# A change to a kernel

A Trainium2 kernel in Tile. Each change is traced through the code before it is run; then its result is given, and at the end why.

## The inputs

The reference program's inputs, by name, type and shape:

~~~text
x: float32 [8, 512, 2048]
ctx_4096: float32 [8, 512, 2048]
mask_Bx1x4096_ff1: float32 [8, 1, 2048]
g_xattn: float32 [1]
g_ffn: float32 [1]
L0_xattn_Wq: float32 [256, 512]
L0_xattn_bq: float32 [256]
L0_xattn_Wk: float32 [256, 512]
L0_xattn_bk: float32 [256]
L0_xattn_Wv: float32 [256, 512]
L0_xattn_bv: float32 [256]
L0_xattn_Wo: float32 [512, 256]
L0_xattn_bo: float32 [512]
L0_ffn_router_weight: float32 [64, 2048]
L0_ffn_router_bias: float32 [64]
L0_ffn_expert_bias: float32 [64, 2048]
~~~

## The kernel

This version passes the check below. Parts that the changes do not touch are left out, as marked.

~~~python
import math
from contextlib import ExitStack
import concourse.bass as bass
import concourse.tile as tile
from concourse import mybir
from concourse.masks import make_identity
from concourse._compat import with_exitstack
F32 = mybir.dt.float32
BF16 = mybir.dt.bfloat16
AF = mybir.ActivationFunctionType
ALU = mybir.AluOpType
AX = mybir.AxisListType
PSUM = bass.MemoryType.PSUM
P = 128
EPS = 1e-5
NEG = -1e9
def bf16_terms(value, n):
    import ml_dtypes
    terms = []
    for _ in range(n):
        t = float(ml_dtypes.bfloat16(value))
        terms.append(t)
# ... lines 23 to 46 left out
):
    nc = tc.nc
    B, D, S = x.shape
    DK = wqT.shape[1]
    E = eb.shape[0]
    H = 8
    DH = DK // H
    W = P
    NM = D // P
    NE = DK // P
    HR = P // DH
    CW = 512
    NCH = S // CW
    NPP = 2
    HW = NPP * W
    NH = CW // HW
    NK = S // P
    KC = CW // P
    NC = B * NCH
    NG = NC * NH
    SPB = NCH * NH
    SW = 512
    scale = 1.0 / math.sqrt(DH)
    const = ctx.enter_context(tc.tile_pool(name="const", bufs=1))
    work = ctx.enter_context(tc.tile_pool(name="work", bufs=2))
    small = ctx.enter_context(tc.tile_pool(name="small", bufs=2))
    ps_sc = ctx.enter_context(tc.tile_pool(name="ps_sc", bufs=1, space=PSUM))
    ps_tr = ctx.enter_context(tc.tile_pool(name="ps_tr", bufs=2, space=PSUM))
    ps_mm = ctx.enter_context(tc.tile_pool(name="ps_mm", bufs=2, space=PSUM))
    ctx.enter_context(tc.manual_schedule())
    def columns(ch):
        return slice((ch % NCH) * CW, (ch % NCH + 1) * CW)
    def rows_of(t, b, cs):
        return t[b, :, cs].rearrange("(m p) s -> p m s", p=P)
    raw, xn, cxs, mks, xr = {}, {}, {}, {}, {}
    def load_raw(b, i):
        m, j = i // (S // SW), i % (S // SW)
        t = work.tile([P, SW], F32, tag="raw", name=f"raw_{b}_{i}")
        nc.sync.dma_start(t, x[b, m * P : (m + 1) * P, j * SW : (j + 1) * SW])
        raw[b, i] = t
    def load_xn(ch):
        t = work.tile([P, NM, CW], F32, tag="xn", name=f"xn_{ch}")
        nc.sync.dma_start(t, rows_of(x, ch // NCH, columns(ch)))
        xn[ch] = t
    def load_cx(ch, h, queue=nc.sync):
        t = work.tile([P, NM, HW], F32, tag="cx", name=f"cx_{ch}_{h}")
        s0 = (ch % NCH) * CW + h * HW
        queue.dma_start(t, rows_of(c, ch // NCH, slice(s0, s0 + HW)))
        cxs[ch, h] = t
    def load_mask(ch):
        t = work.tile([P, CW], F32, tag="mk", name=f"mk_{ch}", bufs=4)
        nc.sync.dma_start(t, masks[ch // NCH, :, columns(ch)].to_broadcast([P, CW]))
        mks[ch] = t
    def load_xr(ch, queue=nc.sync):
        t = work.tile([P, NM, CW], F32, tag="xr", name=f"xr_{ch}", bufs=6)
        queue.dma_start(t, rows_of(x, ch // NCH, columns(ch)))
        xr[ch] = t
    wv_sb = const.tile([P, NM, DK], F32, name="wv_sb")
    wq_sb = const.tile([P, NM, DK], F32, name="wq_sb")
    wk_sb = const.tile([P, NM, DK], F32, name="wk_sb")
    wo_sb = const.tile([P, NE, D], F32, name="wo_sb")
    rw_sb = const.tile([P, NK, E], F32, name="rw_sb")
    eb_sb = const.tile([2 * E, S], F32, name="eb_sb")
    bv_sb = const.tile([P, DK], F32, name="bv_sb")
    rb_sb = const.tile([P, E], F32, name="rb_sb")
    bq_sb = const.tile([P, NE], F32, name="bq_sb")
    bk_sb = const.tile([P, NE], F32, name="bk_sb")
    bo_sb = const.tile([P, NM], F32, name="bo_sb")
    gates = const.tile([P, 2], F32, name="gates")
    for j in range(NCH):
        xr[j] = work.tile([P, NM, CW], F32, tag="xr", name=f"xr_{j}", bufs=6)
# ... lines 118 to 145 left out
    ident = const.tile([P, P], F32, name="ident")
    make_identity(nc, ident)
    ident2 = const.tile([P, E], F32, name="ident2")
    for i in range(2):
        nc.vector.tensor_copy(
            ident2[i * E : (i + 1) * E, :], ident[i * E : (i + 1) * E, i * E : (i + 1) * E]
        )
    ones = const.tile([P, P], F32, name="ones")
    nc.vector.memset(ones, 1.0)
    negw = const.tile([P, P], BF16, name="negw")
    nc.vector.memset(negw, 0.0)
    terms = bf16_terms(NEG, 3)
# ... lines 158 to 160 left out
    d1, d2 = slice(0, NM // 2), slice(NM // 2, NM)
    ws = [const.tile([P, NM // 2, DK], F32, name=f"ws{i}") for i in (1, 2, 4)]
# ... lines 163 to 171 left out
    half = const.tile([P, NM], F32, name="half")
    nc.vector.memset(half, -0.5)
    tgates = const.tile([P, 2], F32, name="tgates")
    rwsum = const.tile([P, E], F32, name="rwsum")
    spare = const.tile([P, 1], F32, name="spare")
    def table_of_exps():
        nc.scalar.activation(spare, half[:, 0:1], AF.Exp)
    st1, ln1, st2, lns, nmrs = {}, {}, {}, {}, {}
    def aggregate(st, n, name, m0=0, m1=NM):
        if name not in lns:
            lns[name] = (
                small.tile([P, NM, 2], F32, tag="mv", name=f"mv{name}", bufs=4),
                small.tile([P, NM], F32, tag="var", name=f"v{name}"),
                small.tile([P, NM], F32, tag="rstd", name=f"rs{name}", bufs=4),
                small.tile([P, NM], F32, tag="newton", name=f"y{name}"),
                small.tile([P, NM], F32, tag="nmean", name=f"nmean{name}", bufs=4),
            )
        mv, v, r = lns[name][:3]
        ms = slice(m0, m1)
        for m in range(m0, m1):
            nc.vector.bn_aggr(mv[:, m, :], st[:, m, :n, :])
        nc.vector.tensor_scalar(v[:, ms], mv[:, ms, 1], EPS, None, ALU.add)
        nc.gpsimd.tensor_tensor(r[:, ms], v[:, ms], half[:, ms], ALU.pow)
    def refine(name, m0=0, m1=NM):
        mv, v, r, y, nmean = lns[name]
        ms = slice(m0, m1)
        nc.vector.tensor_tensor(y[:, ms], r[:, ms], r[:, ms], ALU.mult)
        nc.vector.tensor_tensor(y[:, ms], y[:, ms], v[:, ms], ALU.mult)
        nc.vector.tensor_scalar(y[:, ms], y[:, ms], -0.5, 1.5, ALU.mult, ALU.add)
        nc.vector.tensor_tensor(r[:, ms], r[:, ms], y[:, ms], ALU.mult)
        nc.vector.tensor_scalar(nmean[:, ms], mv[:, ms, 0], -1.0, None, ALU.mult)
        if m1 == NM:
            del lns[name]
        return nmean, r
    def statistics(b, m, piece, x_):
        if b not in st1:
            st1[b] = small.tile([P, NM, S // 512, 6], F32, tag="st1", name=f"st1_{b}")
        nc.vector.bn_stats(st1[b][:, m, piece, :], x_)
    def stats_x(b, i):
        per = S // SW
        m, j = i // per, i % per
        t = raw.pop((b, i))
        for k in range(SW // 512):
            statistics(b, m, j * (SW // 512) + k, t[:, k * 512 : (k + 1) * 512])
    def norm(ch, ms=range(NM), engines=None):
        nmean, rs = ln1[ch // NCH]
        if ch // NCH not in nmrs and not engines:
            nmr = small.tile([P, NM], F32, tag="nmr", name=f"nmr_{ch}")
            nc.vector.tensor_tensor(nmr, nmean, rs, ALU.mult)
            nmrs[ch // NCH] = nmr
        source = xr[ch] if ch < NCH else xn[ch]
        if ch not in xn:
            xn[ch] = work.tile([P, NM, CW], F32, tag="xn", name=f"xn_{ch}")
        for m in ms:
            e = engines[m % 2] if engines else nc.scalar
            if e is nc.scalar:
                e.activation(
                    xn[ch][:, m, :], source[:, m, :], AF.Identity,
                    bias=nmrs[ch // NCH][:, m : m + 1], scale=rs[:, m : m + 1],
                )
                continue
            e.tensor_scalar(
                xn[ch][:, m, :], source[:, m, :], nmean[:, m : m + 1], rs[:, m : m + 1],
                ALU.add, ALU.mult,
            )
    xts = {}
    c1, c2 = slice(0, CW // 2), slice(CW // 2, CW)
    def sums_of_x(ch, k):
        b11, b12 = xn[ch][:, d1, c1], xn[ch][:, d1, c2]
        b21, b22 = xn[ch][:, d2, c1], xn[ch][:, d2, c2]
        if k == 0:
            xts[ch] = work.tile([P, 3, NM // 2, CW // 2], F32, tag="xt", name=f"xt_{ch}", bufs=1)
        t2, t3, t4 = (xts[ch][:, i, :, :] for i in range(3))
        if k == 0:
            nc.gpsimd.tensor_tensor(t3, b22, b12, ALU.subtract)
        elif k == 1:
            nc.gpsimd.tensor_tensor(t2, t3, b11, ALU.add)
        else:
            nc.gpsimd.tensor_tensor(b12, b12, b11, ALU.subtract)
            nc.gpsimd.tensor_tensor(t4, t2, b21, ALU.subtract)
    qss, kss, vTs, m01s, mnegs = {}, {}, {}, {}, {}
    def mask(ch):
        m01 = work.tile([P, CW], F32, tag="m01", name=f"m01_{ch}", bufs=1)
        nc.vector.tensor_scalar(m01, mks[ch], 0.0, scale, ALU.is_gt, ALU.mult)
        mneg = work.tile([P, CW], BF16, tag="mneg", name=f"mneg_{ch}")
        nc.vector.tensor_scalar(mneg, m01, 0.0, None, ALU.is_equal)
        m01s[ch], mnegs[ch] = m01, mneg
        qss[ch] = work.tile([P, NE, CW], F32, tag="qs", name=f"qs_{ch}")
        kss[ch] = work.tile([P, NE, CW], F32, tag="ks", name=f"ks_{ch}")
    late = []
    def product(shape, name, r=None):
        if late:
            late.append(late.pop(0))
            r = late[0]
        if r is not None:
            return ps_sc.tile(shape, F32, tag=f"sc{r}", name=name)
        return ps_mm.tile(shape, F32, tag="mm", name=name)
    def first_queries_and_keys():
        parts = [(w, e, product([P, CW], f"pf_{i}_{e}", NE * i + e))
                 for i, w in enumerate((wq_sb, wk_sb)) for e in range(NE)]
        for m0 in range(0, NM, 2):
            for i, (w, e, pt) in enumerate(parts):
                for m in (m0, m0 + 1):
                    nc.tensor.matmul(
                        pt, w[:, m, e * P : (e + 1) * P], xn[0][:, m, :],
                        start=(m == 0), stop=(m == NM - 1),
                    )
                if m0 == 0:
                    continue
                if i < NE:
                    nc.scalar.activation(
                        qss[0][:, e, :], pt, AF.Identity, bias=bq_sb[:, e : e + 1]
                    )
                else:
                    nc.vector.scalar_tensor_tensor(
                        kss[0][:, e, :], pt, bk_sb[:, e : e + 1], m01s[0], ALU.add, ALU.mult
                    )
            yield
    def queries_and_keys(ch, e, between):
        es = slice(e * P, (e + 1) * P)
        x_, t_ = xn[ch], xts[ch]
        q, k = qss[ch][:, e, :], kss[ch][:, e, :]
        bq_, bk_, m01 = bq_sb[:, e : e + 1], bk_sb[:, e : e + 1], m01s[ch]
        s1, s5, u2, u4 = (
            work.tile([P, CW // 2], F32, tag=t, name=f"{t}_{ch}_{e}", bufs=1)
            for t in ("s1", "s5", "u2", "u4")
        )
        banks = [product([P, 2, CW // 2], f"qk_{ch}_{e}_0")]
        def block(i, w_, xb):
            out_ = banks[i // 2][:, i % 2, :]
            for j in range(NM // 2):
                nc.tensor.matmul(
                    out_, w_[:, j, es], xb[:, j, :], start=(j == 0), stop=(j == NM // 2 - 1)
                )
            return out_
        p1 = block(0, w11, x_[:, d1, c1])
        p6 = block(1, ws2, t_[:, 0, :, :])
# ... lines 309 to 311 left out
        p2 = block(2, w12, x_[:, d2, c1])
        p5 = block(3, ws1, x_[:, d1, c2])
# ... lines 314 to 318 left out
        p7 = block(4, w21, t_[:, 1, :, :])
        p3 = block(5, ws4, x_[:, d2, c2])
        u3 = work.tile([P, CW // 2], F32, tag="s1", name=f"u3_{ch}_{e}", bufs=1)
        nc.vector.scalar_tensor_tensor(u3, p7, bq_, u2, ALU.add, ALU.add)
        nc.gpsimd.tensor_tensor(q[:, c2], u3, s5, ALU.add)
        nc.vector.scalar_tensor_tensor(k[:, c2], p3, bk_, u4, ALU.add, ALU.add)
        between(1)
        banks.append(product([P, 2, CW // 2], f"qk_{ch}_{e}_3"))
        p4 = block(6, w22, t_[:, 2, :, :])
        nc.vector.tensor_tensor(q[:, c1], p4, u3, ALU.add)
        nc.vector.tensor_tensor(k, k, m01, ALU.mult)
    pvs = {}
    def values(ch, h, i, r=None):
        if (ch, h) not in pvs:
            pvs[ch, h] = product([P, NPP, DK], f"pv_{ch}_{h}", r)
        cx, pv = cxs[ch, h], pvs[ch, h]
        for m in range(NM):
            nc.tensor.matmul(
                pv[:, i, :], cx[:, m, i * W : (i + 1) * W], wv_sb[:, m, :],
                start=(m == 0), stop=(m == NM - 1),
            )
    def values_out(ch, h):
        pv = pvs.pop((ch, h))
        del cxs[ch, h]
        vT = work.tile([P, NPP, DK], F32, tag="vT", name=f"vT_{ch}_{h}", bufs=4)
        nc.vector.tensor_tensor(vT, pv, bv_sb[:, None, :].to_broadcast([P, NPP, DK]), ALU.add)
        vTs[ch, h] = vT
    pairs = {}
    def scores(g):
        ch, h = g // NH, g % NH
        sc = [ps_sc.tile([P, NPP, NE, W], F32, tag=f"sc{r}", name=f"sc_{g}_{r}") for r in range(HR)]
        rows = [slice(r * DH, (r + 1) * DH) for r in range(HR)]
        bias = mnegs[ch][:, h * HW : (h + 1) * HW].rearrange("p (a w) -> p a w", w=W)
        for r in range(HR):
            nc.tensor.matmul(
                sc[r], negw[rows[r], :],
                bias[rows[r], :, None, :].to_broadcast([DH, NPP, NE, W]),
                start=True, stop=False,
            )
        for i in range(NPP):
            ws = slice(h * HW + i * W, h * HW + (i + 1) * W)
            for e in range(NE):
                for r in range(HR):
                    nc.tensor.matmul(
                        sc[r][:, i, e, :], qss[ch][rows[r], e, ws], kss[ch][rows[r], e, ws],
                        start=False, stop=(i == NPP - 1 and e == NE - 1),
                    )
        nmx = small.tile([P, HR, NPP, NE], F32, tag="nmx", name=f"nmx_{g}")
        at = [work.tile([P, H, W], F32, tag="at", name=f"at_{g}_{i}", bufs=4) for i in range(NPP)]
        rsum = small.tile([P, NPP, H], F32, tag="rsum", name=f"rsum_{g}")
        pairs[g] = {"sc": sc, "nmx": nmx, "at": at, "rsum": rsum, "atT": {}}
    def maxima(g, rs):
        p = pairs[g]
        for r in rs:
            nc.vector.tensor_reduce(p["nmx"][:, r, :, :], p["sc"][r], AX.X, ALU.max, negate=True)
    def exps(g, q):
        p = pairs[g]
        i = q // 2
        for r in (2 * (q % 2), 2 * (q % 2) + 1):
            for e in range(NE):
                h = e * HR + r
                nc.scalar.activation(
                    p["at"][i][:, h, :], p["sc"][r][:, i, e, :], AF.Exp,
                    bias=p["nmx"][:, r, i, e : e + 1], accum_out=p["rsum"][:, i, h : h + 1],
                )
    def divide(g, i, engine=None):
        p = pairs[g]
        rs = p["rsum"][:, i, :]
        nc.vector.reciprocal(rs, rs)
        (engine or nc.gpsimd).tensor_tensor(
            p["at"][i], p["at"][i], rs[:, :, None].to_broadcast([P, H, W]), ALU.mult
        )
    os_ = {}
    def turn(g, k):
        p = pairs[g]
        i, e = k // NE, k % NE
        if e == 0:
            p["atT"][i] = work.tile([P, H, W], F32, tag="atT", name=f"atT_{g}_{i}")
        pt = ps_tr.tile([P, HR, W], F32, tag="tr", name=f"pt_{g}_{k}")
        for r in range(HR):
            nc.tensor.transpose(pt[:, r, :], p["at"][i][:, e * HR + r, :], ident)
        p["pt"] = pt
    def turned(g, k):
        p = pairs[g]
        i, e = k // NE, k % NE
        nc.scalar.copy(p["atT"][i][:, e * HR : (e + 1) * HR, :], p.pop("pt"))
    def weigh(g):
        p = pairs[g]
        ch, hf = g // NH, g % NH
        if late:
            pa = product([P, NE, NPP, W], f"pa_{g}")
        else:
            pa = ps_tr.tile([P, NE, NPP, W], F32, tag="tr", name=f"pa_{g}")
        for i in range(NPP):
            for h in range(H):
                e, r = h // HR, h % HR
                nc.tensor.matmul(
                    pa[r * DH : (r + 1) * DH, e, i, :], vTs[ch, hf][:, i, h * DH : (h + 1) * DH],
                    p["atT"][i][:, h, :], start=True, stop=True,
                )
        p["pa"] = pa
    def weighed(g):
        ch, hf = g // NH, g % NH
        if hf == 0:
            os_[ch] = work.tile([P, NE, CW], F32, tag="o", name=f"o_{ch}")
        nc.scalar.copy(
            os_[ch][:, :, hf * HW : (hf + 1) * HW],
            pairs[g]["pa"].rearrange("p e i w -> p e (i w)"),
        )
        del pairs[g], vTs[ch, hf]
    x1T, lgT, pos, pls = {}, {}, {}, {}
    whole = slice(0, CW)
    halves = [slice(i * HW, (i + 1) * HW) for i in range(NH)]
    def gelu(ch, cs=whole):
        o = os_[ch][:, :, cs]
        nc.scalar.activation(o, o, AF.Gelu)
    def attend(ch, m, cs=whole, r=None):
        po = product([P, CW], f"po_{ch}_{m}_{cs.start}", r)
        for e in range(NE):
            nc.tensor.matmul(
                po[:, cs], wo_sb[:, e, m * P : (m + 1) * P], os_[ch][:, e, cs],
                start=(e == 0), stop=(e == NE - 1),
            )
        xc = xr[ch][:, m, cs]
        t = work.tile([P, CW], F32, tag="x1T", name=f"t_{ch}_{m}_{cs.start}", bufs=4)
        nc.vector.scalar_tensor_tensor(
            t[:, cs], po[:, cs], bo_sb[:, m : m + 1], mks[ch][:, cs], ALU.add, ALU.mult
        )
        nc.gpsimd.tensor_tensor(xc, t[:, cs], xc, ALU.add)
    st2n = {}
    def statistics2(ch, m, cs=whole):
        b = ch // NCH
        if b not in st2:
            st2[b] = small.tile([P, NM, NCH + 1, 6], F32, tag="st2", name=f"st2_{b}")
        n = st2n.get((b, m), 0)
        st2n[b, m] = n + 1
        nc.vector.bn_stats(st2[b][:, m, n, :], xr[ch][:, m, cs])
    def turn_x(ch, k):
        px = ps_tr.tile([P, NM, P], F32, tag="tr", name=f"px_{ch}_{k}")
        for m in range(NM):
            nc.tensor.transpose(px[:, m, :], xr[ch][:, m, k * P : (k + 1) * P], ident)
        t = work.tile([P, NM, P], F32, tag="x1T", name=f"x1T_{ch}_{k}", bufs=4)
        nc.scalar.copy(t, px)
        x1T[ch, k] = t
    def logits(ch):
        pl = product([P, D], f"pl_{ch}")
        for k in range(KC):
            rows = slice((k % 2) * E, (k % 2 + 1) * E)
            nc.tensor.matmul(
                pl[rows, :], rw_sb[:, (ch % NCH) * KC + k, :],
                x1T.pop((ch, k)).rearrange("p m d -> p (m d)"),
                start=(k < 2), stop=(k >= KC - 2),
            )
        pls[ch] = pl
    def logits_out(ch):
        b = ch // NCH
        pl = pls.pop(ch)
        if ch % NCH == 0:
            lgT[b] = work.tile([P, D], F32, tag="lgT", name=f"lgT_{b}", bufs=1)
            nc.vector.tensor_copy(lgT[b], pl)
        else:
            nc.vector.tensor_tensor(lgT[b], pl, lgT[b], ALU.add)
    experts = {}
    def gather(b):
        pg = ps_tr.tile([P, NM, E], F32, tag="tr", name=f"pg_{b}")
# ... lines 484 to 488 left out
        lg = small.tile([P, NM, E], F32, tag="lg", name=f"lg_{b}", bufs=1)
        nc.scalar.copy(lg, pg)
        experts[b]["lg"] = lg
    def choose(b):
        t = experts[b]
        lg, rs, nmean = t["lg"], t["rs"], t["nmean"]
        for m in range(NM):
            nc.vector.scalar_tensor_tensor(
                lg[:, m, :], rwsum, nmean[:, m : m + 1], lg[:, m, :], ALU.mult, ALU.add
            )
        for m in range(NM):
            nc.vector.scalar_tensor_tensor(
                lg[:, m, :], lg[:, m, :], rs[:, m : m + 1], rb_sb, ALU.mult, ALU.add
            )
        nm = small.tile([P, NM], F32, tag="nm", name=f"nm_{b}")
        nc.vector.tensor_reduce(nm, lg, AX.X, ALU.max, negate=True)
        es = small.tile([P, NM], F32, tag="es", name=f"es_{b}")
        t.update(es=es, nm=nm)
    def choose_exps(b):
        t = experts[b]
        lg, es, nm = t["lg"], t["es"], t["nm"]
        for m in range(NM):
            nc.scalar.activation(
                lg[:, m, :], lg[:, m, :], AF.Exp, bias=nm[:, m : m + 1],
                accum_out=es[:, m : m + 1],
            )
    def select(b):
        t = experts[b]
        lg, es = t["lg"], t["es"]
        nc.vector.reciprocal(es, es)
        nc.vector.tensor_tensor(lg, lg, es[:, :, None].to_broadcast([P, NM, E]), ALU.mult)
        top = small.tile([P, NM, 8], F32, tag="top", name=f"top_{b}")
        rest = small.tile([P, NM, E], F32, tag="rest", name=f"rest_{b}", bufs=1)
        for m in range(NM):
            nc.vector.max(top[:, m, :], lg[:, m, :])
        for m in range(NM):
            nc.vector.match_replace(rest[:, m, :], top[:, m, :], lg[:, m, :], 0.0)
        nc.vector.tensor_tensor(rest, lg, rest, ALU.subtract)
        a = small.tile([P, NM], F32, tag="xa", name=f"xa_{b}")
        d = small.tile([P, NM], F32, tag="xd", name=f"xd_{b}")
        nc.vector.tensor_reduce(a, top, AX.X, ALU.add)
        nc.vector.tensor_tensor(a, a, t["rs"], ALU.mult)
        nc.vector.tensor_scalar_mul(a, a, tgates[:, 1:2])
        nc.vector.tensor_tensor(d, a, t["nmean"], ALU.mult)
        nc.vector.tensor_scalar(a, a, 1.0, None, ALU.add)
        t.update(a=a, d=d, rest=rest)
    def turn_weights(b):
        t = experts[b]
        rest = t.pop("rest")
        wT = small.tile([P, NM // 2, P], F32, tag="wT", name=f"wT_{b}", bufs=1)
        pw = product([P, NM // 2, P], f"pw_{b}", None if late else 1)
        for mp in range(NM // 2):
            nc.tensor.transpose(
                pw[:, mp, :], rest[:, 2 * mp : 2 * mp + 2, :].rearrange("p m e -> p (m e)"), ident
            )
        nc.scalar.copy(wT, pw)
        t["wT"] = wT
    def scale_x(b, k, on_act=False):
        t = experts[b]
        j, mp = k // 2, k % 2
        for m in (2 * mp, 2 * mp + 1):
            xc = xr[b * NCH + j][:, m, :]
            a, d = t["a"][:, m : m + 1], t["d"][:, m : m + 1]
            if on_act:
                nc.scalar.activation(xc, xc, AF.Identity, bias=d, scale=a)
            else:
                nc.gpsimd.tensor_scalar(xc, xc, a, d, ALU.mult, ALU.add)
    def mix(b, k):
        t = experts[b]
        j, mp = k // 2, k % 2
        ch, js = b * NCH + j, slice(j * CW, (j + 1) * CW)
        pb = []
        for i in range(2):
            rows = slice(i * E, (i + 1) * E)
            pt = product([P, CW], f"pb_{b}_{k}_{i}")
            nc.tensor.matmul(pt, t["wT"][rows, mp, :], eb_sb[rows, js], start=True, stop=True)
            pb.append(pt)
        for i in range(2):
            xc = xr[ch][:, 2 * mp + i, :]
            nc.vector.tensor_tensor(xc, pb[i], xc, ALU.add)
        nc.sync.dma_start(
            rows_of(out, b, columns(ch))[:, 2 * mp : 2 * mp + 2, :],
            xr[ch][:, 2 * mp : 2 * mp + 2, :],
        )
        if mp == 1:
            del xr[ch]
    def first_statistics(m0):
        for m in (m0, m0 + 1):
# ... lines 577 to 588 left out
    pvs[1, 0] = ps_tr.tile([P, NPP, DK], F32, tag="tr", name="pv_1_0")
# ... lines 590 to 611 left out
    nc.vector.tensor_scalar_mul(bo_sb, bo_sb, tgates[:, 0:1])
    load_mask(1)
    NPIECE = NM * S // SW
    queue = [(b, i) for b in range(1, B) for i in range(NPIECE)]
    for i in range(2):
        load_raw(*queue.pop(0))
    def router_sums():
        pr = ps_tr.tile([P, E], F32, tag="tr", name="pr")
        for k in range(NK):
            nc.tensor.matmul(pr, ones, rw_sb[:, k, :], start=(k == 0), stop=(k == NK - 1))
        nc.scalar.copy(rwsum, pr)
    LAG = 12
    PER = NPIECE // SPB
    last = NC - 1
    pieces_left = [(b, i) for b in range(1, B) for i in range(NPIECE)]
    for g in range(NG - NH):
        ch, h = g // NH, g % NH
        even = h == 0
        nxt = ch + 1
        g1 = g - 1 if g >= 1 else None
        g2 = g - 2 if g >= 2 else None
        n_pieces = [4, 4, 4, 2, 2][g] if g < 5 else PER
        pieces = [pieces_left.pop(0) for _ in range(n_pieces) if pieces_left]
        mb, mk = (g - LAG) // SPB, (g - LAG) % SPB
        steps = [mk] if mb >= 0 else []
        xch = ch - 2 if even and ch >= 2 else None
        lch = ch - 2 if not even and ch >= 2 else None
        pch = ch - 1 if not even and ch >= 1 else None
        vals = [] if (nxt, h) == (1, 0) or nxt == last else [(nxt, h)]
        b4 = ch // NCH - 1
        fin = g % SPB if b4 >= 0 else None
        def turn_(k):
            if g1 is not None:
                turn(g1, k)
                turned(g1, k)
        def turn_x_(k):
            if xch is not None:
                turn_x(xch, k)
        if even:
            if nxt > 1:
                load_cx(nxt, 1)
            if nxt < last and nxt + 1 >= NCH:
                load_xn(nxt + 1)
        elif nxt < last:
            load_cx(nxt + 1, 0)
        if even and NCH <= ch - 1:
            load_xr(ch - 1)
        scores(g)
        if g2 is not None:
            weigh(g2)
            weighed(g2)
        maxima(g, (0, 1))
        maxima(g, (2, 3))
        def read_x(n):
            for b, i in pieces[:n]:
                stats_x(b, i)
                if queue:
                    load_raw(*queue.pop(0))
            del pieces[:n]
        if len(pieces) > PER:
            read_x(len(pieces) - PER)
        exps(g, 0)
        if even:
            if xch is not None:
                for m in (2, 3):
                    attend(xch, m)
                del os_[xch], mks[xch]
            exps(g, 1)
            exps(g, 2)
            mask(nxt)
            turn_(0)
            turn_(1)
            exps(g, 3)
            if fin != 4:
                for k in steps:
                    scale_x(mb, k)
            divide(g, 0)
            if g == 0:
                load_mask(2)
        else:
            exps(g, 1)
            if lch is not None:
                logits(lch)
                logits_out(lch)
            turn_(0)
            exps(g, 2)
            exps(g, 3)
            if fin == 5 and b4 + 2 < B:
                aggregate(st1.pop(b4 + 2), S // 512, f"1_{b4 + 2}")
            if g == 5:
                aggregate(st1.pop(1), S // 512, "1_1")
            for k in steps:
                scale_x(mb, k)
            divide(g, 0)
        def between(i):
            if even:
                turn_x_(i)
            elif i == 0:
                turn_(1)
                if fin == 3:
                    gather(b4)
                if pch is not None:
                    gelu(pch)
            else:
                turn_(2)
                if pch is not None and nxt < last:
                    load_mask(nxt + 1)
        queries_and_keys(nxt, h, between)
        if fin == 5 and b4 + 2 < B:
            ln1[b4 + 2] = refine(f"1_{b4 + 2}")
        if g == 5:
            ln1[1] = refine("1_1")
        if fin == 3:
            choose(b4)
        divide(g, 1)
        if not even and nxt < last:
            if (nxt + 1) % NCH == 0:
                norm(nxt + 1)
            sums_of_x(nxt + 1, 0)
        if fin == 4:
            select(b4)
        def stats():
            if even and xch is not None:
                for m in range(NM):
                    statistics2(xch, m)
            read_x(len(pieces))
        if fin != 4:
            stats()
        if fin == 2:
            aggregate(st2.pop(b4), NCH, f"2_{b4}")
        if even:
            turn_x_(2)
            for c_, h_ in vals:
                values(c_, h_, 0, 0)
                turn_(2)
                values(c_, h_, 1)
            if not vals:
                turn_(2)
            if nxt < last and (nxt + 1) % NCH:
                norm(nxt + 1, (0, 1))
            for c_, h_ in vals:
                values_out(c_, h_)
            if fin == 4:
                stats()
            turn_x_(3)
            if fin == 4:
                turn_weights(b4)
            turn_(3)
            if nxt < last and (nxt + 1) % NCH:
                norm(nxt + 1, (2, 3))
            if fin == 4:
                for k in steps:
                    scale_x(mb, k)
            if fin == 2:
                nmean, rs = refine(f"2_{b4}")
                experts[b4] = {"nmean": nmean, "rs": rs}
        else:
            turn_(3)
            if pch is not None:
                table_of_exps()
            if fin == 3:
                choose_exps(b4)
            for c_, h_ in vals:
                values(c_, h_, 0, 0)
                values(c_, h_, 1)
                values_out(c_, h_)
            if pch is not None:
                for m in (0, 1):
                    attend(pch, m, r=m + 1)
            if nxt < last:
                sums_of_x(nxt + 1, 1)
                sums_of_x(nxt + 1, 2)
        if g == 1:
            router_sums()
            nc.gpsimd.tensor_scalar_mul(wo_sb, wo_sb, tgates[:, 0:1])
        if g == 3:
            nc.gpsimd.tensor_scalar_mul(eb_sb, eb_sb, tgates[:, 1:2])
        for k in steps:
            mix(mb, k)
    z, b, h0 = last, B - 1, NG - NH
    load_xr(z - 1)
    scores(h0)
    weigh(h0 - 2)
    weighed(h0 - 2)
    maxima(h0, (0, 1))
    maxima(h0, (2, 3))
    exps(h0, 0)
    for m in (2, 3):
        attend(z - 2, m)
    for k in (2, 3):
        scale_x(b - 1, k)
    exps(h0, 1)
    divide(h0, 0)
    turn(h0 - 1, 0)
    turned(h0 - 1, 0)
    values(z, 0, 0)
    turn(h0 - 1, 1)
    turned(h0 - 1, 1)
    values(z, 0, 1)
    values_out(z, 0)
    exps(h0, 2)
    exps(h0, 3)
    divide(h0, 1)
    turn_x(z - 2, 0)
    values(z, 1, 0)
    turn_x(z - 2, 1)
    values(z, 1, 1)
    values_out(z, 1)
    for m in range(NM):
        statistics2(z - 2, m)
    turn(h0 - 1, 2)
    turned(h0 - 1, 2)
    turn_x(z - 2, 2)
    mix(b - 1, 2)
    turn(h0 - 1, 3)
    turned(h0 - 1, 3)
    turn_x(z - 2, 3)
    mix(b - 1, 3)
    load_xr(z)
    g = h0 + 1
    scores(g)
    weigh(g - 2)
    weighed(g - 2)
    maxima(g, (0, 1))
    maxima(g, (2, 3))
    logits(z - 2)
    logits_out(z - 2)
    exps(g, 0)
    for k in (0, 1):
        turn(g - 1, k)
        turned(g - 1, k)
    exps(g, 1)
    divide(g, 0)
    for k in (2, 3):
        turn(g - 1, k)
        turned(g - 1, k)
    exps(g, 2)
    for k in (4, 5, 6, 7):
        scale_x(b - 1, k)
    mix(b - 1, 4)
    weigh(g - 1)
    weighed(g - 1)
    exps(g, 3)
    divide(g, 1)
    for k in (0, 1):
        turn(g, k)
        turned(g, k)
    gelu(z - 1)
    mix(b - 1, 5)
    for k in (2, 3):
        turn(g, k)
        turned(g, k)
    late += [0, 1, 2, 3, None, None]
    weigh(g)
    weighed(g)
    gelu(z)
    mix(b - 1, 6)
    for m in range(NM):
        attend(z - 1, m)
    mix(b - 1, 7)
    for k in range(KC):
        attend(z, k)
        turn_x(z - 1, k)
    table_of_exps()
    logits(z - 1)
    logits_out(z - 1)
    for m in range(NM):
        statistics2(z - 1, m)
        statistics2(z, m)
    for k in range(KC):
        turn_x(z, k)
    aggregate(st2.pop(b), NCH, f"2_{b}")
    logits(z)
    logits_out(z)
    nmean, rs = refine(f"2_{b}")
    experts[b] = {"nmean": nmean, "rs": rs}
    gather(b)
    choose(b)
    choose_exps(b)
    select(b)
    turn_weights(b)
    for k in range(2 * NCH):
        scale_x(b, k, k % 2 == 0)
    for k in range(2 * NCH):
        mix(b, k)
_TRANSPOSED = ["L0_xattn_Wq", "L0_xattn_Wk", "L0_xattn_Wv", "L0_xattn_Wo", "L0_ffn_router_weight"]
_INS = [
    "x", "ctx_4096", "mask_Bx1x4096_ff1", "g_xattn", "g_ffn",
# ... lines 900 to 903 left out
_OUT = ((8, 512, 2048), "float32")
def kernel(**inputs):
# ... lines 906 to 910 left out
    for name in _INS:
# ... lines 912 to 914 left out
        args.append(
            nc.dram_tensor(f"in_{name}", a.shape, mybir.dt.from_np(a.dtype), kind="ExternalInput").ap()
        )
    shape, dtype = _OUT
    res = nc.dram_tensor(
# ... lines 920 to 926 left out
~~~

## The check

Each version is built for the chip and then run in the instruction-level simulator with its race detector on. The run must end, and the outputs must be finite and agree with the reference within bounds. A version can fail by a data race, a semaphore race, a deadlock, NaN or inf, wrong values, a read of memory that it has not written, or a refusal by the build. The simulator fills memory that was never written with NaN and refuses most reads of bytes that still belong to an earlier tile. Tile gives a tile its slot at its first write; tiles of one tag take their slots in the order in which the code first writes them, while other ready work may be reordered; a deadlock over slots is found when the kernel is built.

## Change 1, to the kernel above

~~~diff
--- before.py
+++ after.py
@@ -94,7 +94,7 @@
         queue.dma_start(t, rows_of(c, ch // NCH, slice(s0, s0 + HW)))
         cxs[ch, h] = t
     def load_mask(ch):
-        t = work.tile([P, CW], F32, tag="mk", name=f"mk_{ch}", bufs=4)
+        t = work.tile([P, CW], F32, tag="mk", name=f"mk_{ch}", bufs=3)
         nc.sync.dma_start(t, masks[ch // NCH, :, columns(ch)].to_broadcast([P, CW]))
         mks[ch] = t
     def load_xr(ch, queue=nc.sync):
@@ -150,8 +150,6 @@
         nc.vector.tensor_copy(
             ident2[i * E : (i + 1) * E, :], ident[i * E : (i + 1) * E, i * E : (i + 1) * E]
         )
-    ones = const.tile([P, P], F32, name="ones")
-    nc.vector.memset(ones, 1.0)
     negw = const.tile([P, P], BF16, name="negw")
     nc.vector.memset(negw, 0.0)
     terms = bf16_terms(NEG, 3)
@@ -256,6 +254,7 @@
         mneg = work.tile([P, CW], BF16, tag="mneg", name=f"mneg_{ch}")
         nc.vector.tensor_scalar(mneg, m01, 0.0, None, ALU.is_equal)
         m01s[ch], mnegs[ch] = m01, mneg
+    def new_queries_and_keys(ch):
         qss[ch] = work.tile([P, NE, CW], F32, tag="qs", name=f"qs_{ch}")
         kss[ch] = work.tile([P, NE, CW], F32, tag="ks", name=f"ks_{ch}")
     late = []
@@ -267,6 +266,7 @@
             return ps_sc.tile(shape, F32, tag=f"sc{r}", name=name)
         return ps_mm.tile(shape, F32, tag="mm", name=name)
     def first_queries_and_keys():
+        new_queries_and_keys(0)
         parts = [(w, e, product([P, CW], f"pf_{i}_{e}", NE * i + e))
                  for i, w in enumerate((wq_sb, wk_sb)) for e in range(NE)]
         for m0 in range(0, NM, 2):
@@ -288,10 +288,12 @@
                     )
             yield
     def queries_and_keys(ch, e, between):
+        if e == 0:
+            new_queries_and_keys(ch)
         es = slice(e * P, (e + 1) * P)
         x_, t_ = xn[ch], xts[ch]
         q, k = qss[ch][:, e, :], kss[ch][:, e, :]
-        bq_, bk_, m01 = bq_sb[:, e : e + 1], bk_sb[:, e : e + 1], m01s[ch]
+        bq_, bk_ = bq_sb[:, e : e + 1], bk_sb[:, e : e + 1]
         s1, s5, u2, u4 = (
             work.tile([P, CW // 2], F32, tag=t, name=f"{t}_{ch}_{e}", bufs=1)
             for t in ("s1", "s5", "u2", "u4")
@@ -326,7 +328,7 @@
         banks.append(product([P, 2, CW // 2], f"qk_{ch}_{e}_3"))
         p4 = block(6, w22, t_[:, 2, :, :])
         nc.vector.tensor_tensor(q[:, c1], p4, u3, ALU.add)
-        nc.vector.tensor_tensor(k, k, m01, ALU.mult)
+        nc.vector.tensor_tensor(k, k, m01s[ch], ALU.mult)
     pvs = {}
     def values(ch, h, i, r=None):
         if (ch, h) not in pvs:
@@ -343,6 +345,68 @@
         vT = work.tile([P, NPP, DK], F32, tag="vT", name=f"vT_{ch}_{h}", bufs=4)
         nc.vector.tensor_tensor(vT, pv, bv_sb[:, None, :].to_broadcast([P, NPP, DK]), ALU.add)
         vTs[ch, h] = vT
+    wt = [const.tile([P, NM // 2, P], F32, name=f"wt{i}") for i in (2, 3, 4)]
+    wt2, wt3, wt4 = wt
+    e1, e2 = slice(0, P), slice(P, DK)
+    v11, v12, v21, v22 = wv_sb[:, d1, e1], wv_sb[:, d1, e2], wv_sb[:, d2, e1], wv_sb[:, d2, e2]
+    def sums_of_wv():
+        nc.gpsimd.tensor_tensor(wt3, v22, v12, ALU.subtract)
+        nc.gpsimd.tensor_tensor(v12, v12, v11, ALU.subtract)
+        nc.gpsimd.tensor_tensor(wt2, v22, v12, ALU.subtract)
+        nc.gpsimd.tensor_tensor(wt4, v21, wt2, ALU.subtract)
+        nc.vector.tensor_tensor(bv_sb[:, e2], bv_sb[:, e2], bv_sb[:, e1], ALU.subtract)
+    css = {}
+    def sums_of_c(ch):
+        a11, a21, a22 = cxs[ch, 0][:, d1, :], cxs[ch, 1][:, d1, :], cxs[ch, 1][:, d2, :]
+        t1, t2 = css[ch] = [
+            work.tile([P, NM // 2, HW], F32, tag=f"cs{i}", name=f"cs{i}_{ch}", bufs=1)
+            for i in (1, 2)
+        ]
+        nc.gpsimd.tensor_tensor(t1, a21, a22, ALU.add)
+        nc.gpsimd.tensor_tensor(t2, t1, a11, ALU.subtract)
+        nc.gpsimd.tensor_tensor(a21, a11, a21, ALU.subtract)
+    def values_by_seven(ch, between, banks=range(4)):
+        banks = list(banks)
+        c0, c1_ = cxs[ch, 0], cxs[ch, 1]
+        t1, t2 = css.pop(ch)
+        vt = []
+        for h in range(NH):
+            vTs[ch, h] = work.tile([P, NPP, DK], F32, tag="vT", name=f"vT_{ch}_{h}", bufs=4)
+            vt.append(vTs[ch, h])
+        s1, s5, u2, u4 = (
+            work.tile([P, NPP, P], F32, tag=t, name=f"v{t}_{ch}", bufs=1)
+            for t in ("s1", "s5", "u2", "u4")
+        )
+        def pair(*ops):
+            pv = product([P, len(ops), NPP, P], f"pv_{ch}_{len(banks)}", banks.pop(0))
+            for n, (a, w_) in enumerate(ops):
+                for i in range(NPP):
+                    for j in range(NM // 2):
+                        nc.tensor.matmul(
+                            pv[:, n, i, :], a[:, j, i * W : (i + 1) * W], w_[:, j, :],
+                            start=(j == 0), stop=(j == NM // 2 - 1),
+                        )
+            return [pv[:, n, :, :] for n in range(len(ops))]
+        bias = [bv_sb[:, None, e].to_broadcast([P, NPP, P]) for e in (e1, e2)]
+        p1, p6 = pair((c0[:, d1, :], v11), (t2, wt2))
+        nc.vector.tensor_tensor(s1, p1, bias[0], ALU.add)
+        nc.vector.tensor_tensor(u2, p6, s1, ALU.add)
+        nc.gpsimd.tensor_tensor(t2, c0[:, d2, :], t2, ALU.subtract)
+        between(0)
+        p2, p5 = pair((c0[:, d2, :], v21), (t1, v12))
+        nc.vector.tensor_tensor(vt[0][:, :, e1], p2, s1, ALU.add)
+        nc.vector.tensor_tensor(s5, p5, bias[1], ALU.add)
+        nc.gpsimd.tensor_tensor(u4, u2, s5, ALU.add)
+        between(1)
+        p7, p3 = pair((c1_[:, d1, :], wt3), (t2, v22))
+        u3 = work.tile([P, NPP, P], F32, tag="s1", name=f"vu3_{ch}", bufs=1)
+        nc.vector.tensor_tensor(u3, p7, u2, ALU.add)
+        nc.vector.tensor_tensor(vt[0][:, :, e2], p3, u4, ALU.add)
+        nc.gpsimd.tensor_tensor(vt[1][:, :, e2], u3, s5, ALU.add)
+        between(2)
+        (p4,) = pair((c1_[:, d2, :], wt4))
+        nc.vector.tensor_tensor(vt[1][:, :, e1], p4, u3, ALU.add)
+        del cxs[ch, 0], cxs[ch, 1]
     pairs = {}
     def scores(g):
         ch, h = g // NH, g % NH
@@ -420,7 +484,7 @@
     def weighed(g):
         ch, hf = g // NH, g % NH
         if hf == 0:
-            os_[ch] = work.tile([P, NE, CW], F32, tag="o", name=f"o_{ch}")
+            os_[ch] = work.tile([P, NE, CW], F32, tag="o", name=f"o_{ch}", bufs=1)
         nc.scalar.copy(
             os_[ch][:, :, hf * HW : (hf + 1) * HW],
             pairs[g]["pa"].rearrange("p e i w -> p e (i w)"),
@@ -432,7 +496,7 @@
     def gelu(ch, cs=whole):
         o = os_[ch][:, :, cs]
         nc.scalar.activation(o, o, AF.Gelu)
-    def attend(ch, m, cs=whole, r=None):
+    def attend(ch, m, cs=whole, r=None, engine=None):
         po = product([P, CW], f"po_{ch}_{m}_{cs.start}", r)
         for e in range(NE):
             nc.tensor.matmul(
@@ -444,7 +508,7 @@
         nc.vector.scalar_tensor_tensor(
             t[:, cs], po[:, cs], bo_sb[:, m : m + 1], mks[ch][:, cs], ALU.add, ALU.mult
         )
-        nc.gpsimd.tensor_tensor(xc, t[:, cs], xc, ALU.add)
+        (engine or nc.gpsimd).tensor_tensor(xc, t[:, cs], xc, ALU.add)
     st2n = {}
     def statistics2(ch, m, cs=whole):
         b = ch // NCH
@@ -543,17 +607,18 @@
             )
         nc.scalar.copy(wT, pw)
         t["wT"] = wT
-    def scale_x(b, k, on_act=False):
+    def scale_x(b, k, rows=range(2), engine=None):
         t = experts[b]
         j, mp = k // 2, k % 2
-        for m in (2 * mp, 2 * mp + 1):
+        for i in rows:
+            m = 2 * mp + i
             xc = xr[b * NCH + j][:, m, :]
             a, d = t["a"][:, m : m + 1], t["d"][:, m : m + 1]
-            if on_act:
+            if engine is nc.scalar:
                 nc.scalar.activation(xc, xc, AF.Identity, bias=d, scale=a)
             else:
-                nc.gpsimd.tensor_scalar(xc, xc, a, d, ALU.mult, ALU.add)
-    def mix(b, k):
+                (engine or nc.gpsimd).tensor_scalar(xc, xc, a, d, ALU.mult, ALU.add)
+    def mix(b, k, engines=(nc.vector,) * 2):
         t = experts[b]
         j, mp = k // 2, k % 2
         ch, js = b * NCH + j, slice(j * CW, (j + 1) * CW)
@@ -565,7 +630,7 @@
             pb.append(pt)
         for i in range(2):
             xc = xr[ch][:, 2 * mp + i, :]
-            nc.vector.tensor_tensor(xc, pb[i], xc, ALU.add)
+            engines[i].tensor_tensor(xc, pb[i], xc, ALU.add)
         nc.sync.dma_start(
             rows_of(out, b, columns(ch))[:, 2 * mp : 2 * mp + 2, :],
             xr[ch][:, 2 * mp : 2 * mp + 2, :],
@@ -616,6 +681,8 @@
     for i in range(2):
         load_raw(*queue.pop(0))
     def router_sums():
+        ones = work.tile([P, P], F32, tag="u4", name="ones", bufs=1)
+        nc.vector.memset(ones, 1.0)
         pr = ps_tr.tile([P, E], F32, tag="tr", name="pr")
         for k in range(NK):
             nc.tensor.matmul(pr, ones, rw_sb[:, k, :], start=(k == 0), stop=(k == NK - 1))
@@ -634,10 +701,9 @@
         pieces = [pieces_left.pop(0) for _ in range(n_pieces) if pieces_left]
         mb, mk = (g - LAG) // SPB, (g - LAG) % SPB
         steps = [mk] if mb >= 0 else []
-        xch = ch - 2 if even and ch >= 2 else None
-        lch = ch - 2 if not even and ch >= 2 else None
+        xch = ch - 2 if ch >= 2 else None
         pch = ch - 1 if not even and ch >= 1 else None
-        vals = [] if (nxt, h) == (1, 0) or nxt == last else [(nxt, h)]
+        vch = ch if even and ch >= 2 else None
         b4 = ch // NCH - 1
         fin = g % SPB if b4 >= 0 else None
         def turn_(k):
@@ -647,52 +713,49 @@
         def turn_x_(k):
             if xch is not None:
                 turn_x(xch, k)
+        def read_x(n):
+            for b, i in pieces[:n]:
+                stats_x(b, i)
+                if queue:
+                    load_raw(*queue.pop(0))
+            del pieces[:n]
         if even:
             if nxt > 1:
-                load_cx(nxt, 1)
+                load_mask(nxt)
             if nxt < last and nxt + 1 >= NCH:
                 load_xn(nxt + 1)
-        elif nxt < last:
-            load_cx(nxt + 1, 0)
-        if even and NCH <= ch - 1:
-            load_xr(ch - 1)
+            if NCH <= ch - 1:
+                load_xr(ch - 1)
+        elif nxt >= 2:
+            for i in range(NH):
+                load_cx(nxt, i)
         scores(g)
         if g2 is not None:
             weigh(g2)
             weighed(g2)
         maxima(g, (0, 1))
         maxima(g, (2, 3))
-        def read_x(n):
-            for b, i in pieces[:n]:
-                stats_x(b, i)
-                if queue:
-                    load_raw(*queue.pop(0))
-            del pieces[:n]
         if len(pieces) > PER:
             read_x(len(pieces) - PER)
         exps(g, 0)
         if even:
-            if xch is not None:
-                for m in (2, 3):
-                    attend(xch, m)
-                del os_[xch], mks[xch]
+            turn_(0)
+            turn_(1)
             exps(g, 1)
             exps(g, 2)
-            mask(nxt)
-            turn_(0)
-            turn_(1)
-            exps(g, 3)
+            if vch is not None:
+                sums_of_c(vch)
             if fin != 4:
                 for k in steps:
                     scale_x(mb, k)
-            divide(g, 0)
-            if g == 0:
-                load_mask(2)
         else:
             exps(g, 1)
-            if lch is not None:
-                logits(lch)
-                logits_out(lch)
+            if xch is not None:
+                logits(xch)
+                logits_out(xch)
+                if fin != 3:
+                    for m in range(NM):
+                        statistics2(xch, m)
             turn_(0)
             exps(g, 2)
             exps(g, 3)
@@ -704,8 +767,12 @@
                 scale_x(mb, k)
             divide(g, 0)
         def between(i):
-            if even:
-                turn_x_(i)
+            if even and i == 0:
+                turn_x_(0)
+                exps(g, 3)
+                mask(nxt)
+            elif even:
+                turn_x_(1)
             elif i == 0:
                 turn_(1)
                 if fin == 3:
@@ -714,51 +781,49 @@
                     gelu(pch)
             else:
                 turn_(2)
-                if pch is not None and nxt < last:
-                    load_mask(nxt + 1)
         queries_and_keys(nxt, h, between)
+        if even:
+            divide(g, 0)
         if fin == 5 and b4 + 2 < B:
             ln1[b4 + 2] = refine(f"1_{b4 + 2}")
         if g == 5:
             ln1[1] = refine("1_1")
         if fin == 3:
             choose(b4)
-        divide(g, 1)
-        if not even and nxt < last:
-            if (nxt + 1) % NCH == 0:
-                norm(nxt + 1)
-            sums_of_x(nxt + 1, 0)
+        if not even:
+            divide(g, 1)
+            if nxt < last:
+                if (nxt + 1) % NCH == 0:
+                    norm(nxt + 1)
+                sums_of_x(nxt + 1, 0)
         if fin == 4:
             select(b4)
-        def stats():
-            if even and xch is not None:
+        if even:
+            def between_values(i):
+                if i == 0:
+                    turn_(2)
+                    if nxt < last and (nxt + 1) % NCH:
+                        norm(nxt + 1, (0, 1))
+                elif i == 1:
+                    turn_x_(2)
+                else:
+                    turn_x_(3)
+            if vch is not None:
+                values_by_seven(vch, between_values)
+            else:
+                for i in range(3):
+                    between_values(i)
+            divide(g, 1)
+            if fin == 2:
                 for m in range(NM):
                     statistics2(xch, m)
-            read_x(len(pieces))
-        if fin != 4:
-            stats()
-        if fin == 2:
-            aggregate(st2.pop(b4), NCH, f"2_{b4}")
-        if even:
-            turn_x_(2)
-            for c_, h_ in vals:
-                values(c_, h_, 0, 0)
-                turn_(2)
-                values(c_, h_, 1)
-            if not vals:
-                turn_(2)
-            if nxt < last and (nxt + 1) % NCH:
-                norm(nxt + 1, (0, 1))
-            for c_, h_ in vals:
-                values_out(c_, h_)
-            if fin == 4:
-                stats()
-            turn_x_(3)
+                aggregate(st2.pop(b4), NCH, f"2_{b4}")
             if fin == 4:
                 turn_weights(b4)
             turn_(3)
             if nxt < last and (nxt + 1) % NCH:
                 norm(nxt + 1, (2, 3))
+            read_x(len(pieces))
             if fin == 4:
                 for k in steps:
                     scale_x(mb, k)
@@ -771,13 +836,11 @@
                 table_of_exps()
             if fin == 3:
                 choose_exps(b4)
-            for c_, h_ in vals:
-                values(c_, h_, 0, 0)
-                values(c_, h_, 1)
-                values_out(c_, h_)
-            if pch is not None:
-                for m in (0, 1):
-                    attend(pch, m, r=m + 1)
+            if g == 1:
+                for i in range(NPP):
+                    values(1, 1, i, 0)
+                values_out(1, 1)
+            read_x(len(pieces))
             if nxt < last:
                 sums_of_x(nxt + 1, 1)
                 sums_of_x(nxt + 1, 2)
@@ -786,114 +849,134 @@
             nc.gpsimd.tensor_scalar_mul(wo_sb, wo_sb, tgates[:, 0:1])
         if g == 3:
             nc.gpsimd.tensor_scalar_mul(eb_sb, eb_sb, tgates[:, 1:2])
+            sums_of_wv()
         for k in steps:
             mix(mb, k)
+        if pch is not None:
+            for m in range(NM):
+                attend(pch, m, r=m if m < 2 else None)
+            del os_[pch], mks[pch]
     z, b, h0 = last, B - 1, NG - NH
     load_xr(z - 1)
+    for k in (2, 3):
+        scale_x(b - 1, k)
+    sums_of_c(z)
     scores(h0)
     weigh(h0 - 2)
     weighed(h0 - 2)
     maxima(h0, (0, 1))
     maxima(h0, (2, 3))
     exps(h0, 0)
-    for m in (2, 3):
-        attend(z - 2, m)
-    for k in (2, 3):
-        scale_x(b - 1, k)
+    for k in (0, 1):
+        turn(h0 - 1, k)
+        turned(h0 - 1, k)
     exps(h0, 1)
-    divide(h0, 0)
-    turn(h0 - 1, 0)
-    turned(h0 - 1, 0)
-    values(z, 0, 0)
-    turn(h0 - 1, 1)
-    turned(h0 - 1, 1)
-    values(z, 0, 1)
-    values_out(z, 0)
     exps(h0, 2)
-    exps(h0, 3)
-    divide(h0, 1)
     turn_x(z - 2, 0)
-    values(z, 1, 0)
+    mix(b - 1, 2)
     turn_x(z - 2, 1)
-    values(z, 1, 1)
-    values_out(z, 1)
-    for m in range(NM):
-        statistics2(z - 2, m)
-    turn(h0 - 1, 2)
-    turned(h0 - 1, 2)
-    turn_x(z - 2, 2)
-    mix(b - 1, 2)
-    turn(h0 - 1, 3)
-    turned(h0 - 1, 3)
-    turn_x(z - 2, 3)
     mix(b - 1, 3)
     load_xr(z)
+    divide(h0, 0)
+    exps(h0, 3)
+    for k in (2, 3):
+        turn(h0 - 1, k)
+        turned(h0 - 1, k)
+        turn_x(z - 2, k)
+    def at_half(i):
+        if i != 1:
+            return
+        g = h0 + 1
+        scores(g)
+        weigh(g - 2)
+        weighed(g - 2)
+        maxima(g, (0, 1))
+        maxima(g, (2, 3))
+        exps(g, 0)
+        exps(g, 1)
+    values_by_seven(z, at_half, banks=[None] * 4)
     g = h0 + 1
-    scores(g)
-    weigh(g - 2)
-    weighed(g - 2)
-    maxima(g, (0, 1))
-    maxima(g, (2, 3))
+    divide(h0, 1)
     logits(z - 2)
     logits_out(z - 2)
-    exps(g, 0)
     for k in (0, 1):
         turn(g - 1, k)
         turned(g - 1, k)
-    exps(g, 1)
+    exps(g, 2)
     divide(g, 0)
     for k in (2, 3):
         turn(g - 1, k)
         turned(g - 1, k)
-    exps(g, 2)
-    for k in (4, 5, 6, 7):
-        scale_x(b - 1, k)
-    mix(b - 1, 4)
+    exps(g, 3)
+    gelu(z - 1)
+    divide(g, 1, nc.vector)
     weigh(g - 1)
     weighed(g - 1)
-    exps(g, 3)
-    divide(g, 1)
+    for m in range(NM):
+        statistics2(z - 2, m)
+    late += [0, 1, 2, 3, None, None]
     for k in (0, 1):
         turn(g, k)
         turned(g, k)
-    gelu(z - 1)
-    mix(b - 1, 5)
+    for m in (0, 1):
+        attend(z - 1, m)
     for k in (2, 3):
         turn(g, k)
         turned(g, k)
-    late += [0, 1, 2, 3, None, None]
     weigh(g)
     weighed(g)
     gelu(z)
-    mix(b - 1, 6)
+    for m in (2, 3):
+        attend(z - 1, m)
+    table_of_exps()
+    attend(z, 0, engine=nc.vector)
+    attend(z, 1, engine=nc.vector)
     for m in range(NM):
-        attend(z - 1, m)
-    mix(b - 1, 7)
-    for k in range(KC):
-        attend(z, k)
+        statistics2(z - 1, m)
+    for k in (0, 1):
         turn_x(z - 1, k)
-    table_of_exps()
+    attend(z, 2, engine=nc.vector)
+    for k in (2, 3):
+        turn_x(z - 1, k)
+    attend(z, 3, engine=nc.vector)
+    xz = work.tile([P, KC, NM, P], F32, tag="xn", name="xz")
+    def turn_last(m):
+        px = ps_tr.tile([P, KC, P], F32, tag="tr", name=f"px_{z}_m{m}")
+        for k in range(KC):
+            nc.tensor.transpose(px[:, k, :], xr[z][:, m, k * P : (k + 1) * P], ident)
+        nc.scalar.copy(xz[:, :, m, :], px)
+    for m in (0, 1):
+        turn_last(m)
+        statistics2(z, m)
     logits(z - 1)
     logits_out(z - 1)
-    for m in range(NM):
-        statistics2(z - 1, m)
+    for m in (2, 3):
+        turn_last(m)
         statistics2(z, m)
     for k in range(KC):
-        turn_x(z, k)
+        x1T[z, k] = xz[:, k, :, :]
     aggregate(st2.pop(b), NCH, f"2_{b}")
     logits(z)
     logits_out(z)
+    for k in (4, 5, 6, 7):
+        scale_x(b - 1, k)
     nmean, rs = refine(f"2_{b}")
     experts[b] = {"nmean": nmean, "rs": rs}
     gather(b)
     choose(b)
+    for k in (4, 5):
+        mix(b - 1, k)
     choose_exps(b)
     select(b)
+    for k in (6, 7):
+        mix(b - 1, k)
     turn_weights(b)
+    by_vector, by_gpsimd = ((0, 0), (3, 0), (5, 0)), ((1, 0), (2, 0))
     for k in range(2 * NCH):
-        scale_x(b, k, k % 2 == 0)
-    for k in range(2 * NCH):
-        mix(b, k)
+        for i in range(2):
+            scale_x(b, k, (i,), nc.vector if (k, i) in by_vector
+                    else nc.gpsimd if (k, i) in by_gpsimd else nc.scalar)
+        mix(b, k, (nc.vector, nc.gpsimd if 2 <= k <= 6 else nc.vector))
 _TRANSPOSED = ["L0_xattn_Wq", "L0_xattn_Wk", "L0_xattn_Wv", "L0_xattn_Wo", "L0_ffn_router_weight"]
 _INS = [
     "x", "ctx_4096", "mask_Bx1x4096_ff1", "g_xattn", "g_ffn",
~~~

### Trace

1. The diff, hunk by hunk.
   - `load_mask`: tag `mk` goes from 4 slots to 3.
   - `ones` leaves `const` and becomes a `work` tile of tag `u4`, made in `router_sums`.
   - `qs`/`ks` creation moves from `mask` to `new_queries_and_keys`. `m01s[ch]` is looked up later.
   - `wt2..wt4`, `sums_of_wv`, `sums_of_c` (tags `cs1`, `cs2`) and `values_by_seven` are new.
   - Tag `o` drops to 1 slot.
   - `attend`, `scale_x` and `mix` gain engine arguments.
   - The main loop moves mask loads, `cx` loads, values, attends and statistics.
   - The tail is reordered. It adds `at_half`, `xz` (tag `xn`) and `turn_last`, and its last loop passes engines to `scale_x` and `mix`.

2. Masks. Before the loop `load_mask(1)` is issued. At g=2 (ch=1) `load_mask(nxt)` loads mask 2, with masks 0 and 1 alive. At g=3, pch=0 runs all four attends, then `del os_[pch], mks[pch]`. At g=4 mask 3 comes in, with 1 and 2 alive. A middle trip, ch=10, holds 9, 10 and 11. Three slots suffice. `mask(nxt)` runs in `between(0)` at even g, after the load of that trip.

3. Queries and keys. `if e == 0: new_queries_and_keys(ch)` creates the tiles before any product of that chunk. Is `m01s[ch]` set before its use? `mask(nxt)` is called in `between(0)`, and the multiply `nc.vector.tensor_tensor(k, k, m01s[ch], ALU.mult)` stands after `between(1)`. For e=1 the dictionary still holds it. Some lines of `queries_and_keys` are left out, and a use of the removed local `m01` in them cannot be excluded or assumed.

4. `ones` in tag `u4`: [128,128] is smaller than the [128,256] slot. `memset` writes it on every call before the matmuls read it. The only printed call is at g=1, after that trip's `u4` uses in `queries_and_keys`, and the next `u4` tile waits for the matmuls. No reader of `ones` remains in printed code outside that function.

5. Context loads. At g=1, `values(1, 1, i, 0)` reads `cxs[1,1]`, which the old loop read at g=1 without loading it in the loop, so an earlier line loads it. At g=3 nxt=2 loads `cx_2_0` and `cx_2_1`, and g=4 (vch=2) consumes both. At g=2z-1 nxt=z loads the last pair, read by `sums_of_c(z)` and `values_by_seven(z, ...)`. Two slots fit.

6. Algebra of the seven products, with A as context and B as weights. T1=A21+A22, T2=T1-A11, then A21 becomes A11-A21. `v12` becomes B12-B11, wt2=B22-(B12-B11), wt3=B22-B12 and wt4=B21-wt2.
   - First block: A11B11+A12B21.
   - u2=P1+P6 and u3=u2+P7. The lower right block is u3+P5, and the lower left is u3+A22·wt4.
   - Upper right: u2+P5+(A12-T2)B22.
   - All four match the standard form.
   - Bias: s1 carries b1, and s5 carries b2-b1 through the rewritten `bv_sb[:, e2]`. The sums give b1, b2, b1, b2.
   - `sums_of_wv` runs at g=3. The last plain use of `wv_sb` is at g=1 and the first new use is at g=4.

7. Slots inside `values_by_seven`. `u3` takes tag `s1` (one slot). The last read of old `s1` is the `vt[0][:, :, e1]` add, earlier in code and independent of u3, so no cycle arises. `(p4,) = pair((c1_[:, d2, :], wt4))` passes one tuple, so `ops` has length 1 and the unpack fits. Each `pv` is at most 2*2*128*4 = 2048 bytes, one bank. The `start` flags open groups one after another in the bank. Each group ends before the next starts, so clearing the bits costs nothing.

8. `vT`, four slots: at g=2ch, `weigh(g2)` frees `vTs[ch-1,0]` before the two new tiles, so at most four are live. In the tail z-1 and z hold two each, less those already weighed.

9. Tag `o`, one slot. In the loop `weighed(g2)` at even g=2ch makes `os_[ch-1]`, and it is attended in full at g=2ch+1, before g=2ch+2 makes the next one. In the tail, `weigh(g - 1)`/`weighed(g - 1)` with g-1=h0 makes `os_[z]` by `nc.scalar.copy`, while `attend(z - 1, m)` for m=0..3 comes later in the code and still reads `os_[z-1]`. Does that lock? The copy must wait for attend(z-1,3). In code order that attend stands behind `weigh(g)` on TensorE, which needs `turned(g, k)` on ScalarE, queued behind the waiting copy. In strict code order this is a cycle.

10. Can reordering escape it? With `late` rotating, attend(z-1,0) and attend(z-1,1) take sc1 and sc2, pa takes sc3, and attend(z-1,2) and (z-1,3) take `mm` slots. Four `x1T` slots are free once `logits(z - 2)` is done, and gelu(z-1) precedes the copy. So a scheduler that pulls the attends forward breaks the cycle. One that holds the order under `manual_schedule()` does not. `manual_schedule()` names no engines here and so holds the written order on all of them: this is a slot deadlock at build.

11. `attend(z, m, engine=nc.vector)`: the engine performs `tensor_tensor(xc, t[:, cs], xc, ALU.add)`, with both inputs in SBUF. Legal. `divide(g, 1, nc.vector)` is all SBUF too.

12. `scale_x` with `nc.vector`, `nc.gpsimd` or `nc.scalar`: `xc`, `a` and `d` live in `work` and `small`, all SBUF. `rows` covers i=0 and i=1 once each. Legal.

13. `mix` in the last loop: `mix(b, k, (nc.vector, nc.gpsimd if 2 <= k <= 6 else nc.vector))`. For k=0, engines[1] is vector. For k=2, engines[1] is `nc.gpsimd`, and i=1 executes `engines[i].tensor_tensor(xc, pb[i], xc, ALU.add)`. `pb[1]` is `pt = product([P, CW], ...)`. `product` returns either `ps_sc.tile` or `ps_mm.tile`, both from pools opened with `space=PSUM`. No copy to SBUF intervenes, since `pb.append(pt)` stores the tile itself. So a GpSimd instruction has a PSUM input, for k = 2 to 6. The Trainium skill, page "PSUM — Partial Sum Buffer", states that GpSimd can never touch PSUM and that such an operand fails the back end's verifier. The engine is named outright, so Tile's engine choice does not redirect it.

14. Remaining tail. `xz` is [128, 4, 4, 128] fp32, 8 KiB, equal to `xn`'s [NM, CW]. `turn_last` writes all m before `logits(z)` reads through `x1T[z, k] = xz[:, k, :, :]`, and that view flattens contiguously. `mix(b - 1, 4..7)` keeps the vector defaults. `at_half` runs scores(h0+1) after exps(h0, 3), so the sc slots come free.

15. Space: `o` -4 KiB, `mk` -2 KiB and `ones` -0.5 KiB, against +3 KiB for `wt` and +4 KiB for `cs`. The growth is about 0.5 KiB and the full total cannot be formed.

16. Weighing. The PSUM operand on GpSimd in step 13 is certain on every schedule. The one-slot `o` cycle of steps 9 and 10 would also appear at build. The forecast is a refusal by the build over `nc.gpsimd.tensor_tensor` reading `pb[1]`, with the slot deadlock as second candidate.

Verdict before the run: the build refuses it (chance of passing: 3 in 100).

### Result

The version was refused by the build.

~~~text
ValueError: I-14485 (InstTensorTensor): ins[0], tensor 'pb_7_2_1_14482', is in PSUM, which the Pool engine (nc.gpsimd) cannot read or write, and the compiler refuses it. Issue this instruction on nc.vector or nc.scalar, or give it a tensor in SBUF
  line 1006, in kernel: flamingo_gated_kernel(tc, *args, res)
  line 979, in flamingo_gated_kernel: mix(b, k, (nc.vector, nc.gpsimd if 2 <= k <= 6 else nc.vector))
  line 633, in mix: engines[i].tensor_tensor(xc, pb[i], xc, ALU.add)
~~~

## Trying a fix

Step 13 found it: `pb_7_2_1` is `mix`'s `pb[1]` at b=7, k=2, a PSUM tile named to `nc.gpsimd`. A repair must bring it into SBUF first, which keeps the add on GpSimd. Step 9's `o` cycle waits behind it, so `os_[z]` gets a dead `cx` slot.

~~~diff
--- before.py
+++ after.py
@@ -485,5 +485,8 @@
         ch, hf = g // NH, g % NH
         if hf == 0:
-            os_[ch] = work.tile([P, NE, CW], F32, tag="o", name=f"o_{ch}", bufs=1)
+            os_[ch] = work.tile(
+                [P, NE, CW], F32, tag="cx" if ch == NC - 1 else "o", name=f"o_{ch}",
+                bufs=2 if ch == NC - 1 else 1,
+            )
         nc.scalar.copy(
             os_[ch][:, :, hf * HW : (hf + 1) * HW],
@@ -631,5 +634,9 @@
         for i in range(2):
             xc = xr[ch][:, 2 * mp + i, :]
-            engines[i].tensor_tensor(xc, pb[i], xc, ALU.add)
+            y = pb[i]
+            if engines[i] is nc.gpsimd:
+                y = work.tile([P, CW], F32, tag="x1T", name=f"y_{b}_{k}", bufs=4)
+                nc.scalar.copy(y, pb[i])
+            engines[i].tensor_tensor(xc, y, xc, ALU.add)
         nc.sync.dma_start(
             rows_of(out, b, columns(ch))[:, 2 * mp : 2 * mp + 2, :],
~~~

ScalarE may read PSUM, and GpSimd then adds two SBUF operands. The five copies share four `x1T` slots that are free after `logits(z - 1)`; `os_[z]` fits a 4 KiB `cx` slot whose last reader precedes it. Neither edit adds space. Left over: the SBUF total is close to its limit, and `attend(z, 3)` needs an `x1T` slot freed only by the later `logits(z - 1)`, which holds if engines run ahead of each other. Chance of passing: 62 in 100.

The patched version passed the check.

The run confirms that with both edits the check passes; nothing was run on a chip. The PSUM edit cures the refusal and keeps the five adds on GpSimd, at the price of five ScalarE copies. A copy into SBUF was not the only possible repair, as "must" has it: the message also offers `nc.vector`, which would take these five adds off GpSimd again. The `cx` edit was not tested alone, so the run itself does not show that one `o` slot would have locked; the "waits behind it" written before the run rests on the order that `manual_schedule()` holds. The left-over worries, the SBUF total and `attend(z, 3)`, did not stop it.

## Why change 1 failed

The deciding rule is that GpSimd can neither read nor write PSUM; the message states it, and so does the Trainium skill's page "PSUM — Partial Sum Buffer". The builder raises it while the instruction is traced, before any question of slots is settled. In the earlier kernel `mix` issued this add on `nc.vector`, which may read PSUM.

On a chip. The build refuses this version, so no program exists and nothing reaches a chip.

The trace in hindsight. Step 13 decided it: it followed `pb.append(pt)` back to the two PSUM pools and named k = 2 to 6. Step 3 rested partly on left-out lines, as it says. Step 15 gave only the growth, from printed sizes, and left the total open.

The one-slot `o` cycle of steps 9 and 10 was not reached: the refusal came while `mix` was traced, and that order of slots was never scheduled. The patched version does not have it, since the last output takes a `cx` slot of equal size, free once the last context pair is read.

To carry over. When a change makes the engine of an existing instruction a parameter, trace every operand of that instruction to its pool for each engine passed; a tile in PSUM can be neither an input nor an output of an instruction on GpSimd.
